# A change to a kernel

A Trainium2 kernel in Tile for eight cores. Each change is traced through the code before it is run; then its result is given, and at the end why.

## The inputs

From the reference program:

~~~python
kernel_name = 'mk_seq_preln_d2_jaxref_r8_c6674a'
~~~

The reference program's inputs, by name, type and shape, before any split over the cores:

~~~text
L0_attn_x: bfloat16 [32, 256, 128]
L0_attn_Wkqv: bfloat16 [16, 128, 264]
L0_attn_bkqv: bfloat16 [16, 264]
L0_attn_Wp: bfloat16 [128, 128]
L0_attn_bp: bfloat16 [128]
L0_ffn_gate_w: bfloat16 [16, 128]
L0_ffn_e_bias: bfloat16 [16]
L0_ffn_gate_proj: bfloat16 [16, 64, 128]
L0_ffn_up_proj: bfloat16 [16, 64, 128]
L0_ffn_down_proj: bfloat16 [16, 128, 64]
L0_ffn_shared_gate_w: bfloat16 [64, 128]
L0_ffn_shared_up_w: bfloat16 [64, 128]
L0_ffn_shared_down_w: bfloat16 [128, 64]
L1_attn_wq: bfloat16 [128, 128]
L1_attn_wk: bfloat16 [128, 128]
L1_attn_wv: bfloat16 [128, 128]
L1_attn_wo: bfloat16 [128, 128]
L1_ffn_w1: bfloat16 [128, 512]
L1_ffn_b1: bfloat16 [512]
L1_ffn_w2: bfloat16 [512, 128]
L1_ffn_b2: bfloat16 [128]
~~~

## The kernel

This version passes the check below.

~~~python
import math
from concourse import mybir
import concourse.bass as bass
dt = mybir.dt
A = mybir.AluOpType
AF = mybir.ActivationFunctionType
AX = mybir.AxisListType
BF = dt.bfloat16
F32 = dt.float32
NB = 4
NT = 2
H = 16
def input_shard_spec():
    return {"L0_attn_x": (("core_a", "core_b", "hbm"), None, None)}
def kernel(tc, ins, outs):
    nc = tc.nc
    V, S, G, T = nc.vector, nc.scalar, nc.gpsimd, nc.tensor
    out = outs[0]
    from contextlib import ExitStack
    with ExitStack() as es:
        es.enter_context(nc.allow_low_precision(reason="bf16 operands"))
        wp = es.enter_context(tc.sbuf_pool(name="w", bufs=1))
        sb = es.enter_context(tc.sbuf_pool(name="sb", bufs=2))
        ps = es.enter_context(tc.psum_pool(name="ps", bufs=1))
        def big(name="big"):
            return ps.tile([128, 1024], F32, name=name, tag="big", bufs=2)
        def qs(name="qs", dtype=F32):
            return ps.tile([128, 512 if dtype == F32 else 1024], dtype, name=name, tag="qs", bufs=2)
        def sm(name="sm", dtype=F32):
            return ps.tile([128, 512 if dtype == F32 else 1024], dtype, name=name, tag="sm", bufs=1)
        def acc(name="acc"):
            return ps.tile([128, 512], F32, name=name, tag="acc", bufs=1)
        nc.scalar.preload_act_table_set("natural_log_exp_and_others")
        x0 = wp.tile([128, NB, NT, 128], BF, name="x0")
        xin = ins["L0_attn_x"].rearrange("b (t p) d -> p b t d", p=128)
        wkqv = wp.tile([128, H, 264], BF, name="wkqv")
        wsrc = ins["L0_attn_Wkqv"].rearrange("h d e -> d h e")
        nc.sync.dma_start(out=x0[:, 0:2], in_=xin[:, 0:2])
        nc.scalar.dma_start(out=wkqv[:, 0:4], in_=wsrc[:, 0:4])
        bq = wp.tile([16, 264], BF, name="bq")
        nc.gpsimd.dma_start(out=bq[:], in_=ins["L0_attn_bkqv"][:, :])
        nc.sync.dma_start(out=wkqv[:, 4:8], in_=wsrc[:, 4:8])
        nc.sync.dma_start(out=x0[:, 2:4], in_=xin[:, 2:4])
        nc.sync.dma_start(out=wkqv[:, 8:12], in_=wsrc[:, 8:12])
        nc.sync.dma_start(out=wkqv[:, 12:16], in_=wsrc[:, 12:16])
        bvr = wp.tile([1, 128], BF, name="bvr")
        nc.sync.dma_start(out=bvr[:].rearrange("p (h e) -> p h e", e=8),
                          in_=ins["L0_attn_bkqv"][:, 256:264].unsqueeze(0))
        wpj = wp.tile([128, 128], BF, name="wpj")
        nc.sync.dma_start(out=wpj[:], in_=ins["L0_attn_Wp"][:, :])
        bpr = wp.tile([1, 128], BF, name="bpr")
        nc.sync.dma_start(out=bpr[:], in_=ins["L0_attn_bp"][:].unsqueeze(0))
        gwn = wp.tile([16, 128], BF, name="gwn")
        nc.sync.dma_start(out=gwn[:], in_=ins["L0_ffn_gate_w"][:, :])
        b1n = wp.tile([4, 128], BF, name="b1n")
        nc.sync.dma_start(out=b1n[:], in_=ins["L1_ffn_b1"].rearrange("(c p) -> c p", p=128))
        ebr = wp.tile([128, 16], BF, name="ebr")
        nc.sync.dma_start(out=ebr[:], in_=ins["L0_ffn_e_bias"][:].unsqueeze(0).to_broadcast([128, 16]))
        gpn = sb.tile([128, 8, 128], BF, name="gpn", tag="z2", bufs=3)
        nc.sync.dma_start(out=gpn[:], in_=ins["L0_ffn_gate_proj"].rearrange("(a e) i h -> (e i) a h", e=2))
        upn = sb.tile([128, 8, 128], BF, name="upn", tag="z2", bufs=3)
        nc.sync.dma_start(out=upn[:], in_=ins["L0_ffn_up_proj"].rearrange("(a e) i h -> (e i) a h", e=2))
        dpn = sb.tile([128, 16, 64], BF, name="dpn", tag="z2", bufs=3)
        nc.sync.dma_start(out=dpn[:], in_=ins["L0_ffn_down_proj"].rearrange("e h i -> h e i"))
        sgu = wp.tile([128, 128], BF, name="sgu")
        nc.sync.dma_start(out=sgu[0:64], in_=ins["L0_ffn_shared_gate_w"][:, :])
        nc.sync.dma_start(out=sgu[64:128], in_=ins["L0_ffn_shared_up_w"][:, :])
        sdn = wp.tile([128, 64], BF, name="sdn")
        nc.sync.dma_start(out=sdn[:], in_=ins["L0_ffn_shared_down_w"][:, :])
        wl1 = wp.tile([128, 4, 128], BF, name="wl1")
        for i, n in enumerate(("wq", "wk", "wv", "wo")):
            nc.sync.dma_start(out=wl1[:, i], in_=ins["L1_attn_" + n][:, :])
        w1 = wp.tile([128, 512], BF, name="w1")
        nc.sync.dma_start(out=w1[:], in_=ins["L1_ffn_w1"][:, :])
        w2 = wp.tile([128, 4, 128], BF, name="w2")
        nc.sync.dma_start(out=w2[:], in_=ins["L1_ffn_w2"].rearrange("(c p) d -> p c d", p=128))
        b2r = wp.tile([1, 128], BF, name="b2r")
        nc.sync.dma_start(out=b2r[:], in_=ins["L1_ffn_b2"][:].unsqueeze(0))
        ident = wp.tile([128, 128], BF, name="ident")
        G.memset(ident[:], 1.0)
        G.affine_select(ident[:], ident[:], pattern=[[1, 128]], compare_op=A.is_equal, fill=0.0,
                        base=0, channel_multiplier=-1)
        ones = wp.tile([1, 256], BF, name="ones")
        G.memset(ones[:], 1.0)
        mhalf = wp.tile([128, 2], F32, name="mhalf")
        G.memset(mhalf[:], -0.5)
        epsb = wp.tile([128, 1], F32, name="epsb")
        V.memset(epsb[:], 1e-5)
        warm = wp.tile([128, 512], BF, name="warm")
        V.memset(warm[:], 0.0)
        pwarm = big("pwarm")
        for i in range(9):
            T.matmul(pwarm[:, 0:512], lhsT=warm[:, 0:128], rhs=warm[:])
        def ln_stats(xt, b0, nb):
            st = sb.tile([128, nb, NT, 6], F32, name="st", bufs=4)
            mv = sb.tile([128, nb, NT, 2], F32, name="mv", bufs=4)
            for b in range(nb):
                for t in range(NT):
                    V.bn_stats(st[:, b, t], xt[:, b0 + b, t])
            for b in range(nb):
                for t in range(NT):
                    V.bn_aggr(mv[:, b, t], st[:, b, t])
            return mv
        def rstd_pool(mv):
            rs = sb.tile([128, NT], F32, name="rs", bufs=4)
            G.tensor_scalar(rs[:], mv[:, 0, :, 1], 1e-5, None, A.add)
            G.tensor_tensor(rs[:], rs[:], mhalf[:], A.pow)
            return rs
        def ln_apply(xt, b, mv, rs, xT, neng, ceng, pt):
            xh = sb.tile([128, NT, 128], BF, name="xh", bufs=3)
            if neng == "act":
                nb_ = sb.tile([128, NT], F32, name="nb_", bufs=3)
                V.scalar_tensor_tensor(nb_[:], mv[:, :, 0], -1.0, rs, A.mult, A.mult)
            for t in range(NT):
                if neng == "act":
                    S.activation(xh[:, t], xt[:, b, t], AF.Identity, bias=nb_[:, t:t + 1], scale=rs[:, t:t + 1])
                else:
                    neng.tensor_scalar(xh[:, t], xt[:, b, t], mv[:, t, 0:1], rs[:, t:t + 1], A.subtract, A.mult)
            for t in range(NT):
                T.transpose(pt[:, 128 * t:128 * t + 128], xh[:, t], ident[:])
            (S.copy if ceng == "act" else V.tensor_copy)(xT[:, 256 * b:256 * b + 256], pt[:, 0:256])
        def layernorm_T(xt, b, xT, neng=None, ceng="dve"):
            mv = ln_stats(xt, b, 1)
            rs = rstd_pool(mv)
            ln_apply(xt, b, mv[:, 0], rs[:], xT, neng or V, ceng, sm("pt", BF))
        x1T = wp.tile([128, 1024], BF, name="x1T")
        for b0 in (0, 2):
            mv = ln_stats(x0, b0, 2)
            rs = sb.tile([128, 2, NT], F32, name="rs0")
            S.activation(rs[:], mv[:, :, :, 1], AF.Ln, bias=epsb[:])
            S.activation(rs[:], rs[:], AF.Exp, scale=-0.5)
            for b in (b0, b0 + 1):
                ln_apply(x0, b, mv[:, b - b0], rs[:, b - b0], x1T, V, "act", qs("pt0", BF))
        mh = wp.tile([128, H, 128], BF, name="mh")
        qb = wp.tile([128, H], F32, name="qb")
        bqT = wp.tile([128, H], BF, name="bqT")
        pbq = qs("pbq", BF)
        T.transpose(pbq[:, 0:16], bq[:, 128:256], ident[0:16, 0:16])
        V.tensor_copy(bqT[:], pbq[:, 0:16])
        wT = sb.tile([128, H, 2, 128], BF, name="wT", tag="hp", bufs=2)
        for g in range(4):
            pw = big("pw")
            pwb = pw[:].bitcast(BF)
            for j in range(4):
                for s in range(2):
                    o = (j * 2 + s) * 128
                    T.transpose(pwb[:, o:o + 128], wkqv[:, 4 * g + j, 128 * s:128 * s + 128], ident[:])
            (V.tensor_copy if g % 2 else S.copy)(wT[:, 4 * g:4 * g + 4].rearrange("p a s d -> p (a s d)"), pwb[:, 0:1024])
            pm = big("pm")
            for j in range(4):
                h = 4 * g + j
                T.matmul(pm[:, 128 * j:128 * j + 128], lhsT=wT[:, h, 1], rhs=wT[:, h, 0])
            for j in range(4):
                h = 4 * g + j
                T.matmul(pm[:, 512 + j:513 + j], lhsT=wT[:, h, 0], rhs=bqT[:, h:h + 1])
            (S.copy if g % 2 else V.tensor_copy)(mh[:, 4 * g:4 * g + 4].rearrange("p a d -> p (a d)"), pm[:, 0:512])
            V.tensor_copy(qb[:, 4 * g:4 * g + 4], pm[:, 512:516])
        va = wp.tile([128, NB, NT, H, 9], BF, name="va")
        G.memset(va[:, :, :, :, 8:9], 1.0)
        lrec = wp.tile([128, NB, NT, H], F32, name="lrec")
        x1 = wp.tile([128, NB, NT, 128], F32, name="x1")
        x2T = wp.tile([128, 1024], BF, name="x2T")
        scale = 1.0 / math.sqrt(128.0)
        def l0_v(b):
            pv = qs("pv")
            for t in range(NT):
                tok = slice(256 * b + 128 * t, 256 * b + 128 * t + 128)
                T.matmul(pv[:, 128 * t:128 * t + 128], lhsT=x1T[:, tok], rhs=wkqv[:, :, 256:264], start=True, stop=False)
                T.matmul(pv[:, 128 * t:128 * t + 128], lhsT=ones[:, 0:128], rhs=bvr[:], start=False, stop=True)
            V.tensor_copy(va[:, b, :, :, 0:8].rearrange("p t h e -> p (t h) e"),
                          pv[:, 0:256].rearrange("p (a e) -> p a e", e=8))
        qTs = {}
        def l0_q(b, g):
            if g == 0:
                qTs[b] = sb.tile([128, H, 256], BF, name="qT", tag="qT", bufs=2)
            qT = qTs[b]
            for k in range(2):
                h0 = 4 * g + 2 * k
                pq = qs("pq")
                for j in range(2):
                    T.matmul(pq[:, 256 * j:256 * j + 256], lhsT=mh[:, h0 + j], rhs=x1T[:, 256 * b:256 * b + 256])
                if g == 3 and k == 1:
                    for j in range(2):
                        S.activation(qT[:, h0 + j], pq[:, 256 * j:256 * j + 256], AF.Identity, bias=qb[:, h0 + j:h0 + j + 1])
                else:
                    V.tensor_tensor(qT[:, h0:h0 + 2], pq[:].rearrange("p (j n) -> p j n", j=2),
                                    qb[:, h0:h0 + 2].unsqueeze(2).to_broadcast([128, 2, 256]), A.add)
        def l0_attention(b):
            qT = qTs[b]
            p0 = sb.tile([128, H, 256], BF, name="p0", tag="hp", bufs=2)
            p1 = sb.tile([128, H, 128], BF, name="p1", tag="zc", bufs=2)
            po = acc("po")
            def av(hs):
                for h in hs:
                    T.matmul(po[:, 9 * h:9 * h + 9], lhsT=p0[:, h, 0:128], rhs=va[:, b, 0, h], start=(h == 0), stop=False)
                    o = 144 + 9 * h
                    T.matmul(po[:, o:o + 9], lhsT=p0[:, h, 128:256], rhs=va[:, b, 0, h], start=False, stop=False)
                    T.matmul(po[:, o:o + 9], lhsT=p1[:, h], rhs=va[:, b, 1, h], start=False, stop=(h == H - 1))
            for g in range(4):
                pS = big("pS")
                for k in range(2):
                    h0 = 4 * g + 2 * k
                    T.matmul(pS[:, 512 * k:512 * k + 512], lhsT=x1T[:, 256 * b:256 * b + 128], rhs=qT[:, h0:h0 + 2, :])
                S.activation(p0[:, 4 * g:4 * g + 4].rearrange("p a n -> p (a n)"), pS[:], AF.Exp, scale=scale)
                G.affine_select(p0[:, 4 * g:4 * g + 4, 0:128], p0[:, 4 * g:4 * g + 4, 0:128],
                                pattern=[[0, 4], [1, 128]], compare_op=A.is_ge, fill=0.0, base=0, channel_multiplier=-1)
                if g % 2 == 1:
                    h0 = 4 * (g - 1)
                    pS = big("pS1")
                    for k in range(2):
                        T.matmul(pS[:, 512 * k:512 * k + 512], lhsT=x1T[:, 256 * b + 128:256 * b + 256],
                                 rhs=qT[:, h0 + 4 * k:h0 + 4 * k + 4, 128:256])
                    S.activation(p1[:, h0:h0 + 8].rearrange("p a n -> p (a n)"), pS[:], AF.Exp, scale=scale)
                    G.affine_select(p1[:, h0:h0 + 8], p1[:, h0:h0 + 8],
                                    pattern=[[0, 8], [1, 128]], compare_op=A.is_ge, fill=0.0, base=0, channel_multiplier=-1)
                if b + 1 < NB:
                    if g == 0:
                        l0_v(b + 1)
                    l0_q(b + 1, g)
                if g == 2:
                    av(range(0, 8))
            av(range(8, 16))
            po4 = po[:, 0:288].rearrange("p (a e) -> p a e", e=9)
            lr = lrec[:, b].rearrange("p t h -> p (t h)")
            V.reciprocal(lr, po4[:, :, 8])
            sa = sb.tile([128, NT, 128], BF, name="sa")
            V.tensor_tensor(sa[:].rearrange("p t (h e) -> p (t h) e", e=8), po4[:, :, 0:8],
                            lr.unsqueeze(2).to_broadcast([128, 32, 8]), A.mult)
            proj_residual(sa, b, wpj, bpr, x0, x1)
            layernorm_T(x1, b, x2T, V)
        def proj_residual(sa, b, w, brow, xi, xo):
            pt = sm("ptp", BF)
            for t in range(NT):
                T.transpose(pt[:, 128 * t:128 * t + 128], sa[:, t], ident[:])
            saT = sb.tile([128, 256], BF, name="saT")
            V.tensor_copy(saT[:], pt[:, 0:256])
            pp = sm("pp")
            for t in range(NT):
                o = pp[:, 128 * t:128 * t + 128]
                T.matmul(o, lhsT=saT[:, 128 * t:128 * t + 128], rhs=w, start=True, stop=brow is None)
                if brow is not None:
                    T.matmul(o, lhsT=ones[:, 0:128], rhs=brow[:], start=False, stop=True)
            V.tensor_tensor(xo[:, b].rearrange("p t d -> p (t d)"), xi[:, b].rearrange("p t d -> p (t d)"), pp[:, 0:256], A.add)
        tri4 = wp.tile([128, 4, 4], F32, name="tri4")
        V.memset(tri4[:], 0.0)
        for g in range(1, 4):
            V.memset(tri4[:, g, 0:g], 1.0)
        zfill = wp.tile([128, 16], F32, name="zfill")
        for e in range(16):
            V.memset(zfill[:, e:e + 1], -1e-30 * (e + 1))
        selp = wp.tile([16, 8, 2, 64], BF, name="selp")
        G.memset(selp[:], 1.0)
        G.affine_select(selp[:].rearrange("p a j i -> p (a j) i"), selp[:].rearrange("p a j i -> p (a j) i"),
                        pattern=[[1, 16], [0, 64]], compare_op=A.is_equal, fill=0.0, base=0, channel_multiplier=-1)
        bdm = wp.tile([128, 4, 9], F32, name="bdm")
        V.memset(bdm[:], 0.0)
        for j in range(4):
            V.memset(bdm[32 * j:32 * j + 32, j, :], 1.0)
        wTt = wp.tile([16, 1024], BF, name="wTt")
        gwT = wp.tile([128, 16], BF, name="gwT")
        def router(c):
            NT = 4
            pl = sm("pl")
            for t in range(NT):
                T.matmul(pl[:, 16 * t:16 * t + 16], lhsT=x2T[:, 512 * c + 128 * t:512 * c + 128 * t + 128], rhs=gwT[:])
            sc = sb.tile([128, NT, 16], F32, name="sc")
            f = lambda a: a[:].rearrange("p t e -> p (t e)")
            S.activation(f(sc), pl[:, 0:64], AF.Exp, scale=-1.0)
            V.tensor_scalar(f(sc), f(sc), 1.0, None, A.add)
            V.reciprocal(f(sc), f(sc))
            ch = sb.tile([128, NT, 16], F32, name="ch")
            V.tensor_tensor(ch[:], sc[:], ebr[:].unsqueeze(1).to_broadcast([128, NT, 16]), A.add)
            c4 = ch[:].rearrange("p t (g j k) -> p (t g) j k", j=2, k=2)
            hi = sb.tile([128, 16, 2], F32, name="hi")
            lo = sb.tile([128, 16, 2], F32, name="lo")
            V.tensor_tensor(hi[:], c4[:, :, :, 0], c4[:, :, :, 1], A.max)
            V.tensor_tensor(lo[:], c4[:, :, :, 0], c4[:, :, :, 1], A.min)
            t1 = sb.tile([128, 3, 16], F32, name="t1")
            V.tensor_tensor(t1[:, 0], hi[:, :, 0], hi[:, :, 1], A.max)
            V.tensor_tensor(t1[:, 1], hi[:, :, 0], hi[:, :, 1], A.min)
            V.tensor_tensor(t1[:, 2], lo[:, :, 0], lo[:, :, 1], A.max)
            V.tensor_tensor(t1[:, 1], t1[:, 1], t1[:, 2], A.max)
            gs = sb.tile([128, NT, 4], F32, name="gs")
            V.tensor_tensor(gs[:].rearrange("p t g -> p (t g)"), t1[:, 0], t1[:, 1], A.add)
            cm = sb.tile([128, NT, 4, 4], F32, name="cm")
            ce = sb.tile([128, NT, 4, 4], F32, name="ce")
            mine = gs[:].unsqueeze(3).to_broadcast([128, NT, 4, 4])
            other = gs[:].unsqueeze(2).to_broadcast([128, NT, 4, 4])
            V.tensor_tensor(cm[:], other, mine, A.is_gt)
            V.tensor_tensor(ce[:], other, mine, A.is_equal)
            V.tensor_tensor(ce[:], ce[:], tri4[:].unsqueeze(1).to_broadcast([128, NT, 4, 4]), A.mult)
            V.tensor_tensor(cm[:], cm[:], ce[:], A.add)
            rk = sb.tile([128, NT, 4], F32, name="rk")
            V.tensor_reduce(rk[:].rearrange("p t g -> p (t g)"), cm[:].rearrange("p t g k -> p (t g) k"), AX.X, A.add)
            gm = sb.tile([128, NT, 4], dt.uint32, name="gm")
            V.tensor_scalar(gm[:], rk[:], 2.0, None, A.is_lt)
            tp = sb.tile([128, NT, 16], F32, name="tp")
            V.tensor_copy(tp[:], zfill[:].unsqueeze(1).to_broadcast([128, NT, 16]))
            gmf = sb.tile([128, NT, 16], dt.uint32, name="gmf")
            V.tensor_copy(gmf[:].rearrange("p t (g k) -> p (t g) k", k=4),
                          gm[:].rearrange("p t g -> p (t g)").unsqueeze(2).to_broadcast([128, 16, 4]))
            V.copy_predicated(f(tp), f(gmf), f(ch))
            m8 = sb.tile([128, NT, 8], F32, name="m8")
            rp = sb.tile([128, NT, 16], F32, name="rp")
            for t in range(NT):
                V.max(m8[:, t], tp[:, t])
            V.tensor_copy(m8[:, :, 4:8], m8[:, :, 0:1].to_broadcast([128, NT, 4]))
            wr = sb.tile([128, NT, 16], F32, name="wr")
            for t in range(NT):
                q8 = sb.tile([128, 16], F32, name="q8", bufs=4)
                V.match_replace(out=q8[:], in_to_replace=m8[:, t], in_values=tp[:, t], imm_value=1e30)
                V.tensor_scalar(rp[:, t], q8[:], 1e29, None, A.is_ge)
            V.tensor_tensor(f(wr), f(sc), f(rp), A.mult)
            sm_ = sb.tile([128, NT], F32, name="sm_")
            V.tensor_reduce(sm_[:], wr[:], AX.X, A.add)
            V.tensor_scalar(sm_[:], sm_[:], 1e-20, None, A.add)
            V.reciprocal(sm_[:], sm_[:])
            V.tensor_scalar(sm_[:], sm_[:], 2.5, None, A.mult)
            wb = sb.tile([128, NT, 16], BF, name="wb")
            V.tensor_tensor(wb[:], wr[:], sm_[:].unsqueeze(2).to_broadcast([128, NT, 16]), A.mult)
            pt = sm("ptw", BF)
            for t in range(NT):
                T.transpose(pt[0:16, 128 * t:128 * t + 128], wb[:, t], ident[:])
            S.copy(wTt[:, 512 * c:512 * c + 512], pt[0:16, 0:512])
        guT = wp.tile([128, 2, 8, 128], BF, name="guT")
        sguT = wp.tile([128, 128], BF, name="sguT")
        dT = wp.tile([128, 8, 128], BF, name="dT")
        sdT = wp.tile([64, 128], BF, name="sdT")
        wl1T = wp.tile([128, 4, 128], BF, name="wl1T")
        b1T = wp.tile([128, 4], F32, name="b1T")
        def prep_router():
            pt = sm("ptg", BF)
            T.transpose(pt[:, 0:16], gwn[:], ident[0:16, 0:16])
            T.transpose(pt[:, 16:20], b1n[:], ident[0:4, 0:4])
            V.tensor_copy(gwT[:], pt[:, 0:16])
            V.tensor_copy(b1T[:], pt[:, 16:20])
        def prep_moe():
            for s, src in ((0, gpn), (1, upn)):
                pt = qs("ptm", BF)
                for a in range(8):
                    T.transpose(pt[:, 128 * a:128 * a + 128], src[:, a], ident[:])
                V.tensor_copy(guT[:, s].rearrange("p a d -> p (a d)"), pt[:])
            pt = qs("ptm", BF)
            for a in range(8):
                T.transpose(pt[:, 128 * a:128 * a + 128], dpn[:, 2 * a:2 * a + 2].rearrange("p e i -> p (e i)"), ident[:])
            V.tensor_copy(dT[:].rearrange("p a d -> p (a d)"), pt[:])
            pt = qs("ptm", BF)
            T.transpose(pt[:, 0:128], sgu[:], ident[:])
            T.transpose(pt[0:64, 128:256], sdn[:], ident[:])
            for i in range(4):
                T.transpose(pt[:, 256 + 128 * i:384 + 128 * i], wl1[:, i], ident[:])
            V.tensor_copy(sguT[:], pt[:, 0:128])
            V.tensor_copy(sdT[:], pt[0:64, 128:256])
            V.tensor_copy(wl1T[:].rearrange("p a d -> p (a d)"), pt[:, 256:768])
        x2 = wp.tile([128, NB, NT, 128], F32, name="x2")
        x3T = wp.tile([128, 1024], BF, name="x3T")
        def moe(c, filler=None):
            tok = slice(512 * c, 512 * c + 512)
            hT = sb.tile([128, 9, 512], BF, name="hT", tag="hp", bufs=2)
            wbs = sb.tile([128, 8, 512], BF, name="wbs", tag="qT", bufs=2)
            for a in (8, 0, 1, 2, 3, 4, 5, 6, 7):
                pg = big("pg")
                n = 128 if a < 8 else 64
                if a < 8:
                    T.matmul(pg[:, 0:512], lhsT=guT[:, 0, a], rhs=x2T[:, tok])
                    T.matmul(pg[:, 512:1024], lhsT=guT[:, 1, a], rhs=x2T[:, tok])
                else:
                    T.matmul(pg[0:64, 0:512], lhsT=sguT[:, 0:64], rhs=x2T[:, tok])
                    T.matmul(pg[0:64, 512:1024], lhsT=sguT[:, 64:128], rhs=x2T[:, tok])
                sg = sb.tile([128, 512], BF, name="sg", bufs=4)
                S.activation(sg[0:n], pg[0:n, 0:512], AF.Silu)
                if a < 8:
                    pw = qs("pwb")
                    T.matmul(pw[:], lhsT=selp[:, a].rearrange("p j i -> p (j i)"), rhs=wTt[:, tok])
                    S.copy(wbs[:, a], pw[:])
                    h1 = sb.tile([128, 512], BF, name="h1", bufs=4)
                    V.tensor_tensor(h1[:], sg[:], pg[:, 512:1024], A.mult)
                    (G if a % 2 == 0 and a < 7 else V).tensor_tensor(hT[:, a], h1[:], wbs[:, a], A.mult)
                else:
                    V.tensor_tensor(hT[0:64, a], sg[0:64], pg[0:64, 512:1024], A.mult)
                if filler is not None:
                    filler()
            for bb in range(2):
                b = 2 * c + bb
                py = acc("py")
                for t in range(NT):
                    o = py[:, 128 * t:128 * t + 128]
                    tt = slice(256 * bb + 128 * t, 256 * bb + 128 * t + 128)
                    T.matmul(o, lhsT=hT[0:64, 8, tt], rhs=sdT[:], start=True, stop=False)
                    for a in range(8):
                        T.matmul(o, lhsT=hT[:, a, tt], rhs=dT[:, a], start=False, stop=(a == 7))
                V.tensor_tensor(x2[:, b].rearrange("p t d -> p (t d)"), x1[:, b].rearrange("p t d -> p (t d)"), py[:, 0:256], A.add)
                layernorm_T(x2, b, x3T, "act", "act")
        call = wp.tile([128, NB, NT, 32], F32, name="call")
        fq = [wp.tile([128, NT, 16, 32], BF, name=f"fq{i}") for i in range(2)]
        fk = [wp.tile([128, NT, 16, 32], BF, name=f"fk{i}") for i in range(2)]
        for i in range(2):
            G.memset(fq[i][:, :, :, 15:32], 0.0)
            G.memset(fk[i][:, :, :, 15:32], 0.0)
            G.memset(fq[i][:, :, :, 14:15], 1.0)
            G.memset(fk[i][:, :, :, 14:15], 1.0)
        v9 = wp.tile([128, NB, NT, H, 9], BF, name="v9")
        nv9 = wp.tile([128, NB, NT, H, 9], BF, name="nv9")
        G.memset(v9[:, :, :, :, 8:9], 1.0)
        G.memset(nv9[:, :, :, :, 8:9], -1.0)
        lrec1 = wp.tile([128, NB, NT, H], F32, name="lrec1")
        fqT = wp.tile([128, NB, 4, 256], BF, name="fqT")
        fkT = wp.tile([128, NB, 4, 256], BF, name="fkT")
        gbd = wp.tile([128, NB, 4, 36], BF, name="gbd")
        x3 = wp.tile([128, NB, NT, 128], F32, name="x3")
        x4T = wp.tile([128, 1024], BF, name="x4T")
        def l1_features_gen(b):
            Fq, Fk = fq[b % 2], fk[b % 2]
            pqkv = big("pqkv")
            p3 = pqkv[:].rearrange("p (t c) -> p t c", t=NT)
            for t in range(NT):
                T.matmul(p3[:, t, 0:384], lhsT=x3T[:, 256 * b + 128 * t:256 * b + 128 * t + 128],
                         rhs=wl1T[:, 0:3].rearrange("p a d -> p (a d)"))
            vv = p3[:, :, 256:384].rearrange("p t (h e) -> p t h e", e=8)
            V.tensor_copy(v9[:, b, :, :, 0:8], vv)
            V.tensor_scalar(nv9[:, b, :, :, 0:8], vv, -1.0, None, A.mult)
            sq = sb.tile([128, NT, 32, 8], F32, name="sq", tag="sq", bufs=2)
            S.activation(sq[:].rearrange("p t h e -> p t (h e)"), p3[:, :, 0:256], AF.Square)
            yield
            n2 = sb.tile([128, NT, 32], F32, name="n2")
            V.tensor_reduce(n2[:].rearrange("p t h -> p (t h)"), sq[:].rearrange("p t h e -> p (t h) e"), AX.X, A.add)
            c = call[:, b]
            V.tensor_scalar(c, n2[:], -1.0, 1.0, A.mult, A.add)
            al = sb.tile([128, NT, 32], F32, name="al")
            V.reciprocal(al[:], c)
            yield
            qh = sb.tile([128, NT, 32, 8], BF, name="qh")
            V.tensor_tensor(qh[:], p3[:, :, 0:256].rearrange("p t (h e) -> p t h e", e=8),
                            al[:].unsqueeze(3).to_broadcast([128, NT, 32, 8]), A.mult)
            G.tensor_copy(Fq[:, :, :, 0:8], qh[:, :, 0:16])
            G.tensor_scalar(Fk[:, :, :, 0:8], qh[:, :, 16:32], -4.0, 0.0, A.mult, A.add)
            sq2 = sb.tile([128, NT, 32, 8], F32, name="sq2", tag="sq", bufs=2)
            G.tensor_tensor(sq2[:], qh[:], qh[:], A.mult)
            V.tensor_reduce(n2[:].rearrange("p t h -> p (t h)"), sq2[:].rearrange("p t h e -> p (t h) e"), AX.X, A.add)
            yield
            aa = sb.tile([128, NT, 32, 2], F32, name="aa")
            V.tensor_tensor(aa[:, :, 0:16, 0], n2[:, :, 0:16], c[:, :, 0:16], A.mult)
            V.tensor_copy(aa[:, :, 0:16, 1], al[:, :, 0:16])
            V.scalar_tensor_tensor(aa[:, :, 16:32, 1], n2[:, :, 16:32], 2.0, c[:, :, 16:32], A.mult, A.mult)
            V.tensor_scalar(aa[:, :, 16:32, 0], al[:, :, 16:32], 2.0, None, A.mult)
            hb = sb.tile([128, NT, 32, 2], BF, name="hb")
            lb = sb.tile([128, NT, 32, 2], BF, name="lb")
            V.tensor_copy(hb[:], aa[:])
            V.tensor_tensor(lb[:], aa[:], hb[:], A.subtract)
            for k in range(2):
                G.tensor_copy(Fq[:, :, :, 8 + 3 * k:11 + 3 * k:2], hb[:, :, 0:16, k:k + 1].to_broadcast([128, NT, 16, 2]))
                G.tensor_copy(Fk[:, :, :, 8 + 3 * k:10 + 3 * k], hb[:, :, 16:32, k:k + 1].to_broadcast([128, NT, 16, 2]))
            G.tensor_copy(Fq[:, :, :, 9:13:3], lb[:, :, 0:16])
            G.tensor_copy(Fk[:, :, :, 10:14:3], lb[:, :, 16:32])
            for F, FT in ((Fq, fqT), (Fk, fkT)):
                yield
                pt = qs("ptf", BF)
                for g in range(4):
                    for t in range(NT):
                        T.transpose(pt[:, 256 * g + 128 * t:256 * g + 128 * t + 128],
                                    F[:, t, 4 * g:4 * g + 4].rearrange("p h r -> p (h r)"), ident[:])
                (V.tensor_copy if F is Fq else S.copy)(FT[:, b].rearrange("p g n -> p (g n)"), pt[:])
            yield
            pg = qs("pgb")
            for g in range(4):
                for t in range(NT):
                    T.matmul(pg[:, 36 * g:36 * g + 36], lhsT=Fk[:, t, 4 * g:4 * g + 4].rearrange("p h r -> p (h r)"),
                             rhs=v9[:, b, t, 4 * g:4 * g + 4].rearrange("p h e -> p (h e)"), start=(t == 0), stop=(t == 1))
            V.tensor_tensor(gbd[:, b], pg[:, 0:144].rearrange("p (g c) -> p g c", g=4),
                            bdm[:].rearrange("p j e -> p (j e)").unsqueeze(1).to_broadcast([128, 4, 36]), A.mult)
        unit = [0]
        def l1_attention(b, filler):
            po = acc("po1")
            for g in range(4):
                for t in range(NT):
                    T.matmul(po[:, 144 * t + 36 * g:144 * t + 36 * g + 36], lhsT=fqT[:, b, g, 128 * t:128 * t + 128],
                             rhs=gbd[:, b, g], start=(g == 0 and t == 0), stop=False)
            def av(hp, tT):
                for k in range(2):
                    h = 2 * hp + k
                    for t in range(NT):
                        for m in range(NT):
                            T.matmul(po[:, 144 * t + 9 * h:144 * t + 9 * h + 9], lhsT=tT[:, k, m, 128 * t:128 * t + 128],
                                     rhs=nv9[:, b, m, h], start=False, stop=(h == H - 1 and t == 1 and m == 1))
            pend = []
            for hp in range(8):
                pz = big("pz")
                for k in range(2):
                    h = 2 * hp + k
                    g, j = h // 4, h % 4
                    for m in range(NT):
                        T.matmul(pz[:, 512 * k + 256 * m:512 * k + 256 * m + 256],
                                 lhsT=fkT[32 * j:32 * j + 32, b, g, 128 * m:128 * m + 128],
                                 rhs=fqT[32 * j:32 * j + 32, b, g, :])
                tT = sb.tile([128, 2, NT, 256], BF, name="tT", bufs=4)
                tt = tT[:].rearrange("p h m n -> p (h m n)")
                u = unit[0]
                unit[0] += 1
                kind = (2, 0, 2, 0, 2, 0, 2, 1)[u % 8]
                if kind == 0:
                    z2 = sb.tile([128, 1024], F32, name="z2", tag="z2", bufs=3)
                    S.activation(z2[:], pz[:], AF.Square)
                    S.activation(tt, z2[:], AF.Sqrt, bias=neg1[:])
                elif kind == 1:
                    u_ = sb.tile([128, 1024], BF, name="u_", bufs=2)
                    V.tensor_scalar(u_[:], pz[:], -1.0, 0.0, A.add, A.max)
                    y_ = sb.tile([128, 1024], BF, name="y_", bufs=2)
                    V.tensor_scalar(y_[:], u_[:], 2.0, None, A.add)
                    z2 = sb.tile([128, 1024], BF, name="z2", tag="z2", bufs=3)
                    V.tensor_tensor(z2[:], y_[:], u_[:], A.mult)
                    S.activation(tt, z2[:], AF.Sqrt, bias=tiny[:])
                else:
                    zc = sb.tile([128, 1024], F32, name="zc", tag="zc", bufs=2)
                    V.tensor_scalar(zc[:], pz[:], 1.0, None, A.max)
                    z2 = sb.tile([128, 1024], F32, name="z2", tag="z2", bufs=3)
                    G.tensor_tensor(z2[:], zc[:], zc[:], A.mult)
                    S.activation(tt, z2[:], AF.Sqrt, bias=neg1[:])
                pend.append((hp, tT))
                if len(pend) > 2:
                    av(*pend.pop(0))
                filler()
            for p in pend:
                av(*p)
            po4 = po[:, 0:288].rearrange("p (a e) -> p a e", e=9)
            lr = lrec1[:, b].rearrange("p t h -> p (t h)")
            V.reciprocal(lr, po4[:, :, 8])
            sa = sb.tile([128, NT, 128], BF, name="sa")
            V.tensor_tensor(sa[:].rearrange("p t (h e) -> p (t h) e", e=8), po4[:, :, 0:8],
                            lr.unsqueeze(2).to_broadcast([128, 32, 8]), A.mult)
            return sa
        def l1_post_gen(b, sa):
            proj_residual(sa, b, wl1T[:, 3], None, x2, x3)
            yield
            layernorm_T(x3, b, x4T, "act", "act")
            yield
            yield from ffn_gen(b)
        neg1 = wp.tile([128, 1], F32, name="neg1")
        V.memset(neg1[:], -1.0 + 1e-6)
        tiny = wp.tile([128, 1], F32, name="tiny")
        V.memset(tiny[:], 1e-6)
        yo = wp.tile([128, NB, NT * 128], BF, name="yo")
        every = wp.tile([128, NB, 8, NT * 128], BF, name="every")
        def ffn_gen(b):
            tb = slice(256 * b, 256 * b + 256)
            rT = sb.tile([128, 4, 256], BF, name="rT")
            ph2 = [qs("ph"), qs("ph")]
            for c in range(4):
                T.matmul(ph2[c // 2][:, 256 * (c % 2):256 * (c % 2) + 256], lhsT=w1[:, 128 * c:128 * c + 128], rhs=x4T[:, tb])
            for c in range(4):
                if c % 2:
                    S.activation(rT[:, c], ph2[c // 2][:, 256 * (c % 2):256 * (c % 2) + 256], AF.Relu, bias=b1T[:, c:c + 1])
                else:
                    V.tensor_scalar(rT[:, c], ph2[c // 2][:, 256 * (c % 2):256 * (c % 2) + 256], b1T[:, c:c + 1], 0.0, A.add, A.max)
            yield
            py = qs("py2")
            for t in range(NT):
                o = py[:, 128 * t:128 * t + 128]
                for c in range(4):
                    T.matmul(o, lhsT=rT[:, c, 128 * t:128 * t + 128], rhs=w2[:, c], start=(c == 0), stop=False)
                T.matmul(o, lhsT=ones[:, 0:128], rhs=b2r[:], start=False, stop=True)
            V.tensor_tensor(yo[:, b], x3[:, b].rearrange("p t d -> p (t d)"), py[:, 0:256], A.add)
        prep_router()
        l0_v(0)
        for g in range(4):
            l0_q(0, g)
        for b in range(NB):
            l0_attention(b)
            if b % 2 == 1:
                router(b // 2)
            if b == 0:
                prep_moe()
        fgen = {b: l1_features_gen(b) for b in range(NB)}
        def step(gens):
            def run():
                while gens:
                    try:
                        next(gens[0])
                        return
                    except StopIteration:
                        gens.pop(0)
            return run
        def drain(gens):
            for g in gens:
                for _ in g:
                    pass
        moe(0)
        moe(1, step([fgen[0]]))
        drain([fgen[0]])
        od = out.rearrange("(r b) (t p) d -> p b r t d", b=NB, p=128)
        with tc.collective(replica_groups=[list(range(8))], shared_outs=[every[:]], sems=NB) as cc:
            post = []
            send = []
            for b in range(NB):
                gens = post + ([fgen[b + 1]] if b + 1 < NB else [])
                sa = l1_attention(b, step(gens))
                drain(gens)
                if b > 0:
                    cc.remote_dma_broadcast_einops(every[:, b - 1], yo[:, b - 1], remote_sem=cc.sems[b - 1], repeat="R p f -> S p R f")
                post = [l1_post_gen(b, sa)]
            drain(post)
            cc.remote_dma_broadcast_einops(every[:, NB - 1], yo[:, NB - 1], remote_sem=cc.sems[NB - 1], repeat="R p f -> S p R f")
            for b in range(NB):
                cc.wait_inc(cc.sems[b], 16, acquire=[every[:, b]])
                for t in range(NT):
                    nc.sync.dma_start(out=od[:, b, :, t], in_=every[:, b, :, 128 * t:128 * t + 128])
~~~

## The check

Each version is built for the chip and then run in the instruction-level simulator with its race detector on. The run must end, and the outputs must be finite and agree with the reference within bounds. A version can fail by a data race, a semaphore race, a deadlock, NaN or inf, wrong values, a read of memory that it has not written, or a refusal by the build. The simulator fills memory that was never written with NaN and refuses most reads of bytes that still belong to an earlier tile. Tile gives a tile its slot at its first write; tiles of one tag take their slots in the order in which the code first writes them, while other ready work may be reordered; a deadlock over slots is found when the kernel is built.

## Change 1, to the kernel above

~~~diff
--- before.py
+++ after.py
@@ -33,7 +33,7 @@
         nc.scalar.preload_act_table_set("natural_log_exp_and_others")
         x0 = wp.tile([128, NB, NT, 128], BF, name="x0")
         xin = ins["L0_attn_x"].rearrange("b (t p) d -> p b t d", p=128)
-        wkqv = wp.tile([128, H, 264], BF, name="wkqv")
+        wkqv = sb.tile([128, H, 264], BF, name="wkqv", tag="hp", bufs=2)
         wsrc = ins["L0_attn_Wkqv"].rearrange("h d e -> d h e")
         nc.sync.dma_start(out=x0[:, 0:2], in_=xin[:, 0:2])
         nc.scalar.dma_start(out=wkqv[:, 0:4], in_=wsrc[:, 0:4])
@@ -155,6 +155,8 @@
                 T.matmul(pm[:, 512 + j:513 + j], lhsT=wT[:, h, 0], rhs=bqT[:, h:h + 1])
             (S.copy if g % 2 else V.tensor_copy)(mh[:, 4 * g:4 * g + 4].rearrange("p a d -> p (a d)"), pm[:, 0:512])
             V.tensor_copy(qb[:, 4 * g:4 * g + 4], pm[:, 512:516])
+        wv0 = wp.tile([128, H, 8], BF, name="wv0")
+        G.tensor_copy(wv0[:], wkqv[:, :, 256:264])
         va = wp.tile([128, NB, NT, H, 9], BF, name="va")
         G.memset(va[:, :, :, :, 8:9], 1.0)
         lrec = wp.tile([128, NB, NT, H], F32, name="lrec")
@@ -165,7 +167,7 @@
             pv = qs("pv")
             for t in range(NT):
                 tok = slice(256 * b + 128 * t, 256 * b + 128 * t + 128)
-                T.matmul(pv[:, 128 * t:128 * t + 128], lhsT=x1T[:, tok], rhs=wkqv[:, :, 256:264], start=True, stop=False)
+                T.matmul(pv[:, 128 * t:128 * t + 128], lhsT=x1T[:, tok], rhs=wv0[:].rearrange("p h e -> p (h e)"), start=True, stop=False)
                 T.matmul(pv[:, 128 * t:128 * t + 128], lhsT=ones[:, 0:128], rhs=bvr[:], start=False, stop=True)
             V.tensor_copy(va[:, b, :, :, 0:8].rearrange("p t h e -> p (t h) e"),
                           pv[:, 0:256].rearrange("p (a e) -> p a e", e=8))
@@ -220,6 +222,8 @@
                 if g == 2:
                     av(range(0, 8))
             av(range(8, 16))
+            l0_finish(b, po)
+        def l0_finish(b, po):
             po4 = po[:, 0:288].rearrange("p (a e) -> p a e", e=9)
             lr = lrec[:, b].rearrange("p t h -> p (t h)")
             V.reciprocal(lr, po4[:, :, 8])
@@ -521,6 +525,8 @@
                 filler()
             for p in pend:
                 av(*p)
+            return l1_norm(b, po)
+        def l1_norm(b, po):
             po4 = po[:, 0:288].rearrange("p (a e) -> p a e", e=9)
             lr = lrec1[:, b].rearrange("p t h -> p (t h)")
             V.reciprocal(lr, po4[:, :, 8])
@@ -528,19 +534,19 @@
             V.tensor_tensor(sa[:].rearrange("p t (h e) -> p (t h) e", e=8), po4[:, :, 0:8],
                             lr.unsqueeze(2).to_broadcast([128, 32, 8]), A.mult)
             return sa
-        def l1_post_gen(b, sa):
+        def l1_post_gen(b, sa, dst):
             proj_residual(sa, b, wl1T[:, 3], None, x2, x3)
             yield
             layernorm_T(x3, b, x4T, "act", "act")
             yield
-            yield from ffn_gen(b)
+            yield from ffn_gen(b, dst)
         neg1 = wp.tile([128, 1], F32, name="neg1")
         V.memset(neg1[:], -1.0 + 1e-6)
         tiny = wp.tile([128, 1], F32, name="tiny")
         V.memset(tiny[:], 1e-6)
         yo = wp.tile([128, NB, NT * 128], BF, name="yo")
         every = wp.tile([128, NB, 8, NT * 128], BF, name="every")
-        def ffn_gen(b):
+        def ffn_gen(b, dst):
             tb = slice(256 * b, 256 * b + 256)
             rT = sb.tile([128, 4, 256], BF, name="rT")
             ph2 = [qs("ph"), qs("ph")]
@@ -558,7 +564,133 @@
                 for c in range(4):
                     T.matmul(o, lhsT=rT[:, c, 128 * t:128 * t + 128], rhs=w2[:, c], start=(c == 0), stop=False)
                 T.matmul(o, lhsT=ones[:, 0:128], rhs=b2r[:], start=False, stop=True)
-            V.tensor_tensor(yo[:, b], x3[:, b].rearrange("p t d -> p (t d)"), py[:, 0:256], A.add)
+            V.tensor_tensor(dst[:, b], x3[:, b].rearrange("p t d -> p (t d)"), py[:, 0:256], A.add)
+        yf = wp.tile([128, NB, NT * 128], BF, name="yf")
+        G.memset(yf[:], 0.0)
+        onesq = wp.tile([128, 128], BF, name="onesq")
+        G.memset(onesq[:], 1.0)
+        bad = wp.tile([128, 1], dt.int32, name="bad")
+        def guard():
+            okm = sb.tile([128, 768], BF, name="okm", tag="sq", bufs=2)
+            l_ = lrec[:].rearrange("p b t h -> p (b t h)")
+            c_ = call[:].rearrange("p b t h -> p (b t h)")
+            G.tensor_scalar(okm[:, 0:128], l_, 1e-30, 1.0, A.is_ge, A.mult)
+            G.tensor_scalar(okm[:, 128:256], l_, 1e30, 1.0, A.is_le, A.mult)
+            G.tensor_scalar(okm[:, 256:512], c_, -1.0, 1.0, A.is_le, A.mult)
+            G.tensor_scalar(okm[:, 512:768], c_, -1e6, 1.0, A.is_ge, A.mult)
+            pk = qs("pk")
+            T.matmul(pk[:, 0:384], lhsT=onesq[:], rhs=okm[:, 0:384], start=True, stop=False)
+            T.matmul(pk[:, 0:384], lhsT=onesq[:], rhs=okm[:, 384:768], start=False, stop=True)
+            cnt = sb.tile([128, 1], F32, name="cnt")
+            V.tensor_reduce(cnt[:], pk[:, 0:384], AX.X, A.add)
+            V.tensor_scalar(bad[:], cnt[:], 128.0 * 768.0 - 0.5, None, A.is_lt)
+            return nc.values_load(bad[0:1, 0:1], min_val=0, max_val=1)
+        def l0_safe(b):
+            for g in range(4):
+                l0_q(b, g)
+            qT = qTs[b]
+            po = acc("po")
+            for t in range(NT):
+                for h in range(H):
+                    pS = qs("pSs")
+                    T.matmul(pS[:, 0:256], lhsT=qT[:, h, 128 * t:128 * t + 128], rhs=x1T[:, 256 * b:256 * b + 256])
+                    s_ = sb.tile([128, 256], F32, name="s_", tag="sq", bufs=2)
+                    S.copy(s_[:], pS[:, 0:256])
+                    G.affine_select(s_[:], s_[:], pattern=[[-1, 256]], compare_op=A.is_ge, fill=-3e38,
+                                    base=128 * t, channel_multiplier=1)
+                    nm = sb.tile([128, 1], F32, name="nm")
+                    V.tensor_reduce(nm[:], s_[:], AX.X, A.max)
+                    V.tensor_scalar(nm[:], nm[:], -scale, None, A.mult)
+                    pr = sb.tile([128, 256], BF, name="pr", tag="saT")
+                    S.activation(pr[:], s_[:], AF.Exp, scale=scale, bias=nm[:])
+                    av_rows(po, t, h, pr, va[:, b])
+            l0_finish(b, po)
+        def av_rows(po, t, h, pr, v):
+            pt = sm("pts", BF)
+            for m in range(NT):
+                T.transpose(pt[:, 128 * m:128 * m + 128], pr[:, 128 * m:128 * m + 128], ident[:])
+            pT = sb.tile([128, 256], BF, name="pT", tag="sa")
+            V.tensor_copy(pT[:], pt[:, 0:256])
+            o = 144 * t + 9 * h
+            for m in range(NT):
+                T.matmul(po[:, o:o + 9], lhsT=pT[:, 128 * m:128 * m + 128], rhs=v[:, m, h],
+                         start=(t == 0 and h == 0 and m == 0), stop=(t == 1 and h == H - 1 and m == 1))
+        def l1_safe(b, identf, selc):
+            pqkv = big("pqkv")
+            p3 = pqkv[:].rearrange("p (t c) -> p t c", t=NT)
+            for t in range(NT):
+                T.matmul(p3[:, t, 0:384], lhsT=x3T[:, 256 * b + 128 * t:256 * b + 128 * t + 128],
+                         rhs=wl1T[:, 0:3].rearrange("p a d -> p (a d)"))
+            V.tensor_copy(v9[:, b, :, :, 0:8], p3[:, :, 256:384].rearrange("p t (h e) -> p t h e", e=8))
+            n2 = sb.tile([128, NT, 32], F32, name="n2")
+            c = sb.tile([128, NT, 32], F32, name="al")
+            FT = []
+            for k in range(2):
+                F = sb.tile([128, NT, 16, 32], F32, name="Fs", tag="zc", bufs=2)
+                V.memset(F[:].rearrange("p t h r -> p (t h r)"), 0.0)
+                qk = p3[:, :, 128 * k:128 * k + 128].rearrange("p t (h e) -> p t h e", e=8)
+                sq = sb.tile([128, NT, 16, 8], F32, name="sqs", tag="sq", bufs=2)
+                V.tensor_copy(F[:, :, :, 0:8], qk)
+                V.tensor_tensor(sq[:], F[:, :, :, 0:8], F[:, :, :, 0:8], A.mult)
+                n_ = n2[:, :, 16 * k:16 * k + 16]
+                for t in range(NT):
+                    V.tensor_reduce(n2[:, t, 16 * k:16 * k + 16], sq[:, t], AX.X, A.add)
+                V.tensor_scalar(c[:, :, 16 * k:16 * k + 16], n_, -1.0, 1.0, A.mult, A.add)
+                V.memset(F[:, :, :, 8 + (1 - k):9 + (1 - k)], 1.0)
+                V.tensor_copy(F[:, :, :, 8 + k:9 + k], n_.unsqueeze(3))
+                if k == 1:
+                    V.tensor_scalar(F[:, :, :, 0:8], F[:, :, :, 0:8], -2.0, None, A.mult)
+                    V.tensor_copy(F[:, :, :, 10:11], c[:, :, 16:32].unsqueeze(3))
+                fT = sb.tile([128, 4, 256], F32, name="fTs", tag="z2", bufs=3)
+                for g in range(4):
+                    pt = sm("ptf")
+                    for t in range(NT):
+                        T.transpose(pt[:, 128 * t:128 * t + 128], F[:, t, 4 * g:4 * g + 4].rearrange("p h r -> p (h r)"), identf)
+                    S.copy(fT[:, g], pt[:, 0:256])
+                FT.append(fT)
+            fqs, fks = FT
+            po = acc("po1")
+            for t in range(NT):
+                for h in range(H):
+                    g, j = h // 4, h % 4
+                    r = slice(32 * j, 32 * j + 32)
+                    pz = qs("pzs")
+                    T.matmul(pz[:, 0:256], lhsT=fqs[r, g, 128 * t:128 * t + 128], rhs=fks[r, g])
+                    T.matmul(pz[:, 256:512], lhsT=selc[r], rhs=fks[r, g])
+                    ds = sb.tile([128, 256], F32, name="ds", tag="sg", bufs=4)
+                    V.tensor_scalar(ds[:], pz[:, 256:512], c[:, t, h:h + 1], 1e-6, A.mult, A.max)
+                    V.reciprocal(ds[:], ds[:])
+                    rs = sb.tile([128, 256], F32, name="rss", tag="h1", bufs=4)
+                    V.tensor_tensor(ds[:], ds[:], pz[:, 0:256], A.mult)
+                    V.tensor_scalar(ds[:], ds[:], 0.0, None, A.max)
+                    S.activation(rs[:], ds[:], AF.Sqrt)
+                    V.tensor_scalar(ds[:], ds[:], 1.0, None, A.add)
+                    S.activation(ds[:], ds[:], AF.Sqrt)
+                    V.tensor_tensor(rs[:], rs[:], ds[:], A.add)
+                    nm = sb.tile([128, 1], F32, name="nm")
+                    V.tensor_reduce(nm[:], rs[:], AX.X, A.min)
+                    V.reciprocal(rs[:], rs[:])
+                    V.tensor_scalar(rs[:], rs[:], nm[:], None, A.mult)
+                    pr = sb.tile([128, 256], BF, name="pr", tag="saT")
+                    V.tensor_tensor(pr[:], rs[:], rs[:], A.mult)
+                    av_rows(po, t, h, pr, v9[:, b])
+            return l1_norm(b, po)
+        def fallback():
+            identf = sb.tile([128, 128], F32, name="identf", tag="qh")
+            V.tensor_copy(identf[:], ident[:])
+            selc = sb.tile([128, 128], F32, name="selc", tag="qh")
+            G.memset(selc[:], 0.0)
+            for j in range(4):
+                G.affine_select(selc[:], selc[:], pattern=[[0, 128]], compare_op=A.not_equal, fill=1.0,
+                                base=-(32 * j + 10), channel_multiplier=1)
+            for b in range(NB):
+                l0_safe(b)
+            for c in range(2):
+                router(c)
+                moe(c)
+            for b in range(NB):
+                sa = l1_safe(b, identf[:], selc)
+                drain([l1_post_gen(b, sa, yf)])
         prep_router()
         l0_v(0)
         for g in range(4):
@@ -589,16 +721,23 @@
         od = out.rearrange("(r b) (t p) d -> p b r t d", b=NB, p=128)
         with tc.collective(replica_groups=[list(range(8))], shared_outs=[every[:]], sems=NB) as cc:
             post = []
-            send = []
+            def send(b):
+                V.copy_predicated(yo[:, b], bad[:].bitcast(dt.uint32).to_broadcast([128, 256]), yf[:, b])
+                cc.remote_dma_broadcast_einops(every[:, b], yo[:, b], remote_sem=cc.sems[b], repeat="R p f -> S p R f")
             for b in range(NB):
                 gens = post + ([fgen[b + 1]] if b + 1 < NB else [])
                 sa = l1_attention(b, step(gens))
                 drain(gens)
-                if b > 0:
-                    cc.remote_dma_broadcast_einops(every[:, b - 1], yo[:, b - 1], remote_sem=cc.sems[b - 1], repeat="R p f -> S p R f")
-                post = [l1_post_gen(b, sa)]
+                if b == NB - 2:
+                    with tc.If(guard() > 0):
+                        fallback()
+                    for bb in range(NB - 2):
+                        send(bb)
+                elif b == NB - 1:
+                    send(b - 1)
+                post = [l1_post_gen(b, sa, yo)]
             drain(post)
-            cc.remote_dma_broadcast_einops(every[:, NB - 1], yo[:, NB - 1], remote_sem=cc.sems[NB - 1], repeat="R p f -> S p R f")
+            send(NB - 1)
             for b in range(NB):
                 cc.wait_inc(cc.sems[b], 16, acquire=[every[:, b]])
                 for t in range(NT):
~~~

### Trace

1. The diff in order.
 - `wkqv` leaves pool `wp` and becomes an `sb` tile of tag "hp", bufs 2.
 - `wv0` [128,16,8] BF is copied on GpSimd from `wkqv[:, :, 256:264]`, and `l0_v` uses it as rhs.
 - `l0_finish` and `l1_norm` split off the ends of the two attentions.
 - `l1_post_gen` and `ffn_gen` take a destination, `yo` or `yf`.
 - New `yf`, `onesq`, `bad`, `guard`, `l0_safe`, `av_rows`, `l1_safe`, `fallback`, on tags that include sq, saT, sa, zc, z2, sg, h1, qh, qT and on PSUM tags qs, sm, acc, big.
 - In the collective, `send(b)` adds a `copy_predicated`. The guard and `tc.If` stand at b == 2, and sends 0 and 1 come after them.

2. Tag "hp". Bytes per partition: `wkqv` 16·264·2 = 8448, `wT` 8192, `p0` 8192, `hT` 9·512·2 = 9216. The slot was already 9216, so nothing grows and `wp` loses 8448. First writes run wkqv, wT, p0(0), p0(1), and so on. Can p0(0) ever obtain a slot? `wkqv` is last read by the transposes of g = 3 and by `G.tensor_copy(wv0[:], wkqv[:, :, 256:264])`. Neither needs p0, and `l0_v(1)` inside attention 0 reads `wv0`. p0(0) waits only for earlier work, and p0(1) follows `wT`'s last matmul. No cycle.

3. `wv0` order: its columns are (h e), 128 wide, the same order as the old rhs slice. It is written before `l0_v(0)` in the code, so Tile orders the matmul after the copy. Both GpSimd operands are in SBUF.

4. `guard()`. At b == 2, `gens` was post(1) plus fgen[3], and `drain(gens)` precedes the test. So `call[:, 3]` is written, as are 0 to 2, and `lrec` is complete from layer 0. The flattened widths are 4·2·16 = 128 and 4·2·32 = 256; `okm` columns 0:128, 128:256, 256:512, 512:768 are all covered. `pk` 0:384 accumulates two halves with start then not, in one bank. Each column reaches at most 256, and 384·256 = 98304 = 128·768. The threshold is 98303.5, so `bad` is 0 when all tests hold and 1 otherwise, on all partitions because `onesq` is all ones. The 1536 bytes of `okm` fit the 2048 of `sq`.

5. Does `bad` match the mask shape in `send`? `NT` at module level is 2, so `yo[:, b]` is [128, 256]; the router's `NT = 4` is local. The mask [128,1] is viewed as uint32 and broadcast to 256, and `yf[:, b]` is 256 wide. The mask is 4 bytes and the data 2 bytes; the earlier `copy_predicated` had 4-byte data. The Trainium skill names no equal-width rule for it, so this stays a small uncertainty. `yf` has `G.memset(yf[:], 0.0)` over everything, so an untaken branch leaves no unwritten byte.

6. Order of sends. send(0) and send(1) come inside iteration 2, after its drain and the `If`; post(0) was drained at b = 1 and post(1) at b = 2. At b = 3 `gens` is post(2), drained before `send(2)`. `send(3)` follows `drain(post)`. Each b is sent once, on `cc.sems[b]`, with the same waits of 16. `copy_predicated` rewrites `yo[:, b]` before the broadcast reads it, a tracked write and read. No remote operation lies in the `If`, so cores that branch differently still send the same number.

7. Slots alive across the `If`. `sa` of b = 2 is returned before the block, and post(2) reads it after the block. Tag "sa" has two slots, and inside the block `pT` (512 bytes, as `sa`) and the `sa` of `l0_finish` and of `l1_norm` use the tag. Does the block starve? One slot is held and one is free. Each `pT` is released after its two matmuls, and the next takes the free slot; `l0_finish`'s `sa` is released by the transposes in `proj_residual`. At most one extra tile is needed at a time. Under allocation from a free pool this proceeds. Were slots taken in strict rotation, the second such tile would wait for post(2) behind the block; the described free pool does not do that.

8. Other tags in the block. `identf` and `selc` hold both qh slots; the last `qh` belonged to fgen[3], already drained. `Fs` 4096 matches zc, `fTs` 4096 matches z2 with three buffers and two live, `ds` and `rss` 1024 match sg and h1. PSUM: `po` in acc, `pqkv` in big, `pz` in qs, transposes in sm with one buffer each copied out before the next. `po1` of attention 2 is released by `l1_norm` before the block. No holder waits for a later one.

9. `av_rows` accumulation. Only t = 0, h = 0, m = 0 has start. By the Trainium skill's PSUM page that clears the bank's bits, so each later column group overwrites at m = 0 and adds at m = 1. Offset 144t + 9h ends at 288. `pz` uses two starting matmuls on disjoint columns, neither accumulating, so the cleared bits keep the data.

10. Operand legality. Fp32 transposes have fp32 input, identity and `sm` output. `fqs[r]`, `fks[r]` and `selc[r]` share start partition 32j. `selc` has a one at 32j+10 by `not_equal` fill, and `F[..., 10:11]` of k = 1 holds 1 − |k|². q rows 8 and 9 are |q|² at 8 and 1 at 9, k rows are 1 at 8 and |k|² at 9, and k's 0:8 is scaled by −2: this is |q−k|². Row 10 of q stays 0 from the memset. Vector instructions have at most one PSUM input, and GpSimd reads none.

11. State after the block. The fallback rewrites x1, x2T, wTt, x2, x3T, x3, x4T, v9, lrec and lrec1, and it writes `yf`. Attention 3 reads fqT, fkT, gbd, nv9, which it leaves alone. post(2) and post(3) write `yo` from whatever `x2` holds, and when `bad` is 1 `yf` replaces it; when 0 nothing changed. Both ways the value is consistent.

12. Space: wp loses 8448, and gains 256 + 2048 + 256 plus small tiles. No excess.

13. Weighing. No certain fault is met. The riskiest access is tag "sa" inside the `If` while `sa`(2) lives, closed by the second free slot and the single-tile use in `av_rows`. Remaining doubts are the builder's treatment of a large conditional inside the collective and the mixed-width predicate. The forecast is a pass.

Verdict before the run: it passes the check (chance of passing: 73 in 100).

### Result

The version deadlocked.

~~~text
concourse.bass_interp.DeadlockException: Deadlock detected!
Tile pT_2463 (needed by I-2396, BassTileConditionalBlock from kernel.py::732) is waiting for a slot of tag 'sa' of pool 'sb' (bufs=2); only 1 of that tag's slots is held (by sa_2349), but this control-flow block can't start until as many are free as its body uses.
If the tiles on a line above must be live at the same time, raise bufs= for their tag or give some of them another tag.
Core 0, ins I-9383, InstCopyPredicated from kernel.py::725 deadlocked waiting for instruction I-6538, InstTensorTensor from kernel.py::567 to complete in instruction I-9383
Core 0, ins I-9384, InstRemoteDMABroadcastHostgenTriggerAnt from kernel.py::726 deadlocked waiting for instruction I-9383, InstCopyPredicated from kernel.py::725 to complete in instruction I-9384
Core 0, ins I-9385, InstCopyPredicated from kernel.py::725 deadlocked waiting for instruction I-7486, InstTensorTensor from kernel.py::567 to complete in instruction I-9385
Core 0, ins I-9386, InstRemoteDMABroadcastHostgenTriggerAnt from kernel.py::726 deadlocked waiting for instruction I-9385, InstCopyPredicated from kernel.py::725 to complete in instruction I-9386
Core 0, ins I-9386, InstRemoteDMABroadcastHostgenTriggerAnt from kernel.py::726 deadlocked waiting for instruction I-9384, InstRemoteDMABroadcastHostgenTriggerAnt from kernel.py::726 to start in instruction I-9386
Core 0, ins I-9388, InstMatmult from kernel.py::480 deadlocked waiting for instruction I-8522, InstMatmult from kernel.py::616 to start in instruction I-9388
Core 0, ins I-9389, InstMatmult from kernel.py::480 deadlocked waiting for instruction I-8522, InstMatmult from kernel.py::616 to start in instruction I-9389
Core 0, ins I-9389, InstMatmult from kernel.py::480 deadlocked waiting for instruction I-9388, InstMatmult from kernel.py::480 to start in instruction I-9389
[cut]
~~~

## Trying a fix

The message says that the `tc.If` block (line 732) needs the slots of tag 'sa' that its body uses, and that one of the two is held by `sa_2349`. That is likely the `sa` which `l1_norm` returns for b = 2. Its last readers are the transposes of `proj_residual` in `post` for b = 2, drained only at b = 3, after the block. The body writes `pT` with `tag="sa"` and two further `sa` tiles. Step 7 counted one live tile at a time, but the block claims its slots as a whole before it starts: two needed, one free. The body's use of tag "sa" and the block's place set it off. The tile that outlives the block needs a tag that the body never uses. Raising `bufs=` might let the body claim the third slot as well. No other rotating tile lives across line 732.

~~~diff
--- before.py
+++ after.py
@@ -526,10 +526,10 @@
             for p in pend:
                 av(*p)
-            return l1_norm(b, po)
-        def l1_norm(b, po):
+            return l1_norm(b, po, "sa1")
+        def l1_norm(b, po, tag="sa"):
             po4 = po[:, 0:288].rearrange("p (a e) -> p a e", e=9)
             lr = lrec1[:, b].rearrange("p t h -> p (t h)")
             V.reciprocal(lr, po4[:, :, 8])
-            sa = sb.tile([128, NT, 128], BF, name="sa")
+            sa = sb.tile([128, NT, 128], BF, name="sa", tag=tag)
             V.tensor_tensor(sa[:].rearrange("p t (h e) -> p (t h) e", e=8), po4[:, :, 0:8],
                             lr.unsqueeze(2).to_broadcast([128, 32, 8]), A.mult)
~~~

The tile held over the block now sits in tag "sa1", used only by `l1_attention`, so both slots of "sa" are free when the `If` starts. The new tag costs 2·512 = 1024 bytes per partition, against the 8448 that `wkqv` gave up and about 2560 that new tiles took. What may still show is a fault that the deadlock hid: the 4-byte mask over 2-byte data, or the fallback itself if `bad` is 1. Chance of passing: 77 in 100.

The patched version passed the check.

The run confirms that a separate tag for the held tile lets the block start; it does not show that the guard ever chose `fallback`, and the patched version was not run on a chip. The patch cures the fault and costs 1024 bytes per partition. "two further `sa` tiles" are two lines, each run four times, so eight tiles. Moving all the body's tiles off "sa" would be another mend.

## Why change 1 failed

A Tile `If` is scheduled as a discrete unit, and the message adds that it starts only when as many slots of a tag are free as its body uses. Before the change no conditional stood between `l1_norm`'s write of `sa` and its transposes. These cannot overtake the block either: their `ptp` shares the one-buffer tag "sm" with tiles inside it, and tiles of one tag are first written in code order.

On a chip. The build stops while the instructions are being ordered, so no program exists and nothing reaches a chip.

The trace in hindsight. Step 7 found the right place, and its "One slot is held and one is free" agrees with the message. What was false is the conclusion "Under allocation from a free pool this proceeds." It assumed that tiles inside the `If` can take the single free slot one after another. Its remark about strict rotation was beside the point, since the message does not name rotation.

Step 8's "No holder waits for a later one" holds for the tags it lists, but it leaves out this `sa`. Step 13 named this access as the riskiest and repeated the mistaken closure. Its doubt about the mixed-width predicate did not come true: the patched version passed with that line unchanged. The recounted figures stand: 98304 for the guard, and 8448 and 9216 bytes for tag "hp".

To carry over. When a conditional is inserted between a tile's write and its last read, check whether the body uses the same tag: the whole block needs its slots free before it starts, so a tile held across it may leave too few even when one slot is free.
